# A change to a kernel

A Trainium2 kernel in raw Bass. Each change is traced through the code before it is run; then its result is given, and at the end why.

## The inputs

From the reference program:

~~~python
kernel_name = 'mk_vit_tower_d1_tok_img256_r4_ccaee5'
~~~

The reference program's inputs, by name, type and shape:

~~~text
x: float32 [4, 64, 56, 56]
L0_tok_w1: float32 [192, 64]
L0_tok_b1: float32 [192]
L0_tok_w2: float32 [64, 64]
L0_tok_b2: float32 [64]
L0_tok_pos_emb: float32 [7, 7]
L0_attn_Wq: float32 [64, 64]
L0_attn_Wk: float32 [64, 64]
L0_attn_Wv: float32 [64, 64]
L0_ffn_Wr: float32 [64, 8]
L0_ffn_br: float32 [8]
L0_ffn_W1: float32 [8, 64, 128]
L0_ffn_b1: float32 [8, 128]
L0_ffn_W2: float32 [8, 128, 64]
L0_ffn_b2: float32 [8, 64]
L0_ffn_gamma: float32 [64]
L0_ffn_beta: float32 [64]
~~~

## The kernel

This version passes the check below. Parts that the changes do not touch are left out, as marked.

~~~python
import math
import numpy as np
import concourse.bass as bass
from concourse import mybir
from contextlib import ExitStack
F32 = mybir.dt.float32
F16 = mybir.dt.float16
BF16 = mybir.dt.bfloat16
I32 = mybir.dt.int32
LOW = F16
ALU = mybir.AluOpType
ACT = mybir.ActivationFunctionType
AX = mybir.AxisListType
B, C, HT = 4, 64, 56
WS, NH = 4, 8
WT = WS * WS
NTOK = HT * HT
NW = HT // WS
NPAIR = NW * NW // 2
TILES = -(-NTOK // 128)
UT = 5
UPB = TILES // UT
UNITS = B * UPB
UP = UT * 4
UC = UP * WT
UTOK = UT * 128
HF = UTOK // 2
NE, NF = 8, 128
EPS = 1e-5
RW = HT + 2
RAWW = 6 + HT * RW + 2
KC = 512
NKC = 3
UPRIGHT = 12
REST = NTOK - 128 * UPRIGHT - KC * NKC
CAPACITY = float(math.ceil(B * NTOK * 1.25 / NE))
HEAD_ROWS = 20
C_ID, C_REP, C_HEAD, C_BLOCK, C_EDGE = 0, 128, 256, 264, 272
C_RANK = C_EDGE + TILES * WT
C_DIAG = C_RANK + NE
C_END = C_DIAG + B
# ... lines 42 to 68 left out
W_END = 595
X_W1, X_W2, X_B2, X_B1, X_B2T = 0, NF, NF + C, NF + 2 * C, NF + 2 * C + 1
X_END = NF + 2 * C + 2
def vit_tower(nc, x, wts, Wq, Wk, Wv, Wr, br, experts, gamma, beta, cst, out, tok):
    ctx = ExitStack()
    with ctx:
        def sb(name, shape, dt=F32):
            return ctx.enter_context(nc.sbuf_tensor(name, shape, dt))
        def sem(name):
            return ctx.enter_context(nc.semaphore(name))
        two = ctx.enter_context(nc.psum_tensor("banks34", [128, 1024], F32))
        bank = [two[:, 512 * (i - 3):512 * (i - 3) + 512] if i in (3, 4) else ctx.enter_context(nc.psum_tensor(f"bank{i}", [128, 512], F32)) for i in range(8)]
# ... lines 81 to 83 left out
        xv = sb("xv", [128, B * TILES, C])
        xt = sb("xt", [128, B * TILES * 128], F16)
# ... lines 86 to 100 left out
        def cut(n, dt=F32):
            words = n if dt in (F32, I32) else -(-n // 2)
            a = scr[:, at[0]:at[0] + words]
            at[0] += words
            assert at[0] <= 22300, at[0]
            return a if dt == F32 else a.bitcast(dt)
# ... lines 107 to 123 left out
        GROUP = 5
        NP = 2 * GROUP
        GROUPS = TILES // GROUP
        un = cut(UTOK)
        p32 = [cut(UTOK) for _ in range(NP)]
        qh = [cut(UTOK, F16) for _ in range(3)]
        ql = [cut(UTOK, F16) for _ in range(3)]
# ... lines 131 to 157 left out
        sc = sb("sc", [128, 4])
# ... lines 159 to 162 left out
        S = {n: sem(n) for n in (
# ... lines 164 to 187 left out
            "win_scores_ready",
            "scores_max_ready",
            "scores_shifted",
            "win_exp_ready",
            "probs_transposed",
            "probs_t_copied",
            "win_out_ready",
            "win_out_picked",
            "win_out_transposed",
            "win_out_t_copied",
            "projection_ready",
            "residual_ready",
            "variance_ready",
            "root_ready",
            "tokens_normed",
            "tokens_transposed",
            "tokens_t_copied",
            "window_phase_done",
            "glob_weights_centred",
            "glob_products_ready",
            "product_max_ready",
            "product_part_ready",
            "job_computed",
            "job_used",
            "query_high",
            "maxima_ready",
            "energies_ready",
            "exp_ready",
            "step_added",
            "sums_copied",
            "expert_input_ready",
            "expert_input_transposed",
            "expert_input_t_copied",
            "router_step_vector",
            "router_step_tensor",
            "logits_shifted",
            "router_exp_ready",
# ... lines 225 to 241 left out
            def __init__(self, eng, name):
                self.eng, self.sem, self.n = eng, S[name], 0
            def __call__(self, ins, lag=0, meanwhile=None):
                self.n += 1
                ins.then_inc(self.sem, 1)
                if meanwhile:
                    meanwhile()
                if self.n > lag:
                    self.eng.wait_ge(self.sem, self.n - lag)
            def mark(self, ins):
                self.n += 1
                ins.then_inc(self.sem, 1)
                return self.n
            def done(self, n):
                self.eng.wait_ge(self.sem, n)
        def halves(ap):
            return ap.rearrange("p (n q) -> p n q", q=WT)
        def bc(ap, shape):
            return ap.to_broadcast(shape)
        def tk(ap, c=C):
            return ap.rearrange("p (t c) -> p t c", c=c)
        def unit_tiles(u):
            return slice(u * UT, u * UT + UT)
        PAIRS = UT * NKC
        LEAD = 5
        def global_order():
            queue = [(i, n) for i in range(1, UNITS) for n in range(PAIRS)]
            def pairs(n):
                got = []
                for _ in range(min(n, len(queue))):
                    i, k = queue.pop(0)
                    got.append(("M", i, k))
                    if k == PAIRS - 1:
                        got.append(("L", i, 0))
                return got
            work = [("Q", 0, 0), ("Q", 0, 1)] + [("M", 0, n) for n in range(PAIRS)] + [("L", 0, 0)]
            work += [("Q", 1, 0), ("Q", 1, 1), ("T", 0, 0), ("T", 0, 1)]
            for g in range(UNITS * GROUPS):
                j, r = divmod(g, GROUPS)
                steps = [GROUP * r + k for k in range(GROUP)]
                work += [("E", j, k) for k in steps]
                if r == GROUPS - 1 and j + 1 < UNITS:
                    work += [("T", j + 1, 0), ("T", j + 1, 1)]
                work += [("V", j, steps[0])]
                if r == 0 and j >= 1:
                    work += [("F", j - 1, 0)]
                work += [("V", j, steps[1])]
                work += pairs(3)
                work += [("V", j, k) for k in steps[2:]]
                if g < LEAD:
                    work += pairs(1)
                if r == 2 and j + 2 < UNITS:
                    work += [("Q", j + 2, 0), ("Q", j + 2, 1)]
            return work + [("F", UNITS - 1, 0)]
        global_work = global_order()
        WRITES = {"E": 2, "M": 2, "L": 1, "Q": 1, "T": 1, "F": 1, "V": 0}
        STEP_NS = {"E": 136, "V": 270, "M": 222, "Q": 138, "T": 40, "F": 112, "L": 120}
        LAST_NS = {"E": 136, "V": 270, "M": 4, "Q": 276, "T": 140, "F": 1005, "L": 100}
        DONE_NS = {"E": 300, "V": 432, "M": 386, "Q": 300, "T": 220, "F": 275, "L": 200}
        TURN_NS = 95
        HANDOVER_NS = 56
        def norm_ns(i, n):
            r, k = divmod(n, GROUP)
            if i == 0:
                return 0
            if r == 1:
                return (715, 525, 525, 521, 120)[k]
            return {(2, GROUP - 1): 690, (3, GROUP - 1): 800}.get((r, k), 0)
        def bank_order():
            free = {k: 0 for k in (0, 1, 2, 3, 5, 6, 7)}
            pe, act, dve, last, choice = 0, 0, 0, "E", {}
            exp_end, step_end, sums, shifted = {}, {}, {}, {}
            for kind, i, n in global_work:
                wait = 0
                if kind == "V":
                    wait = max(exp_end[i, n], sums.get(i - 1, 0) if n == 0 else 0)
                elif kind == "E" and n == 0:
                    wait = shifted[i]
                    if i >= 1:
                        act = max(act, step_end[i - 1, TILES - 1] + 100) + 910
                        sums[i - 1] = act + HANDOVER_NS
                elif kind == "F" and i < UNITS - 1:
                    wait = sums[i]
                for part in range(max(WRITES[kind], 1)):
                    if kind == "V":
                        ready = wait
                    elif (kind, n) == ("T", 1):
                        k = choice[kind, i, 0, 0]
                        ready = 0
                    else:
                        k = min(free, key=lambda z: (free[z], z))
                        if (kind, i) == ("F", UNITS - 1):
                            k = 5
                        ready = max(wait, free[k])
                    if kind == "M" and part == 1:
                        pe = max(pe, ready)
                    else:
                        pe = max(pe + (STEP_NS[kind] if kind == last else STEP_NS[kind] + TURN_NS), ready) + LAST_NS[kind]
                    last, done = kind, pe + DONE_NS[kind]
                    if kind == "V":
                        step_end[i, n] = done
                        dve += norm_ns(i, n)
                        continue
                    choice[kind, i, n, part] = k
                    start = max(dve, done + 40)
                    if kind == "E":
                        g = i * TILES + n
                        start = max(act, done + 108, step_end[divmod(g - NP, TILES)] + 80 if g >= NP else 0)
                        act, end = start + 410, start + 530
                        exp_end[i, n] = end + HANDOVER_NS
# ... lines 352 to 367 left out
        job_of, njobs = {}, 0
        for kind, i, n in global_work:
# ... lines 370 to 372 left out
        STAGES = 8
        def unit_of(it, stage):
            u = it - stage
            return u if 0 <= u < UNITS else None
        def bands_needed(u):
            b, s_ = u // UPB, u % UPB
            return NW * b + min(NW, -(-UP * (s_ + 1) // (NW // 2)))
        def band_rows(u):
            s_ = u % UPB
            return list(range(8 * UT * s_ // NW, min(NW, 8 * UT * (s_ + 1) // NW)))
        def band(b, a_):
            return (out[b].rearrange("(a i b j) c -> a b i (j c)", a=NW, i=WS, b=NW)[a_],
                    tok[b].rearrange("(n i j) c -> n i (j c)", i=WS, j=WS)[a_ * NW:(a_ + 1) * NW])
        def out_bank(kind, i, n, part=0):
            return bank[bank_of[kind, i, n, part]]
        @block.sync
        def _(sp):
            def load_x(b):
                head = HEAD_ROWS if b == 0 else 0
                image = []
                for hf in range(2):
                    off = 4 * (1 - hf)
                    image.append(raw[b % 2][64 * hf:64 * hf + 64, off:off + HT * RW].rearrange("p (r c) -> p r c", c=RW))
                    if head:
                        sp.dma_start(image[hf][:, 0:head, 0:HT], x[b, :, 2:2 + head, :]).then_inc(S["image_head_loaded"], 16)
                for hf, im in enumerate(image):
                    sp.dma_start(im[:, head:HT - 2, 0:HT], x[b, :, 2 + head:HT, :]).then_inc(S[f"image_loaded{b % 2}"], 16)
                    sp.dma_start(im[:, HT - 2:HT, 0:HT], x[b, :, 0:2, :]).then_inc(S[f"image_loaded{b % 2}"], 16)
            sp.dma_start(wt[:, :], wts).then_inc(S["win_weights_loaded"], 16)
            load_x(0)
            load_x(1)
            for d, s in ((wq2, Wq), (wk2, Wk), (wv2, Wv)):
                for hf in range(2):
                    sp.dma_start(d[:, 64 * hf:64 * hf + 64], s).then_inc(S["glob_weights_loaded"], 16)
            sp.dma_start(wr[:, :], Wr).then_inc(S["glob_weights_loaded"], 16)
            sp.dma_start(brr[:, :], br.to_broadcast([B, NE])).then_inc(S["glob_weights_loaded"], 16)
            sp.dma_start(gar[:, :], gamma.to_broadcast([128, C])).then_inc(S["glob_weights_loaded"], 16)
            sp.dma_start(ber[:, :], beta.to_broadcast([128, C])).then_inc(S["glob_weights_loaded"], 16)
            for b in range(2, B):
                sp.wait_ge(S["band_ordered"], NW * (b - 1))
                load_x(b)
            sp.wait_ge(S["window_phase_done"], 1)
            sp.wait_ge(S["expert_chosen"], 2)
            for b in range(B):
                for k in range(2):
                    e = sp.value_load(chosen_at[b:b + 1, k:k + 1], min_val=0, max_val=NE - 1)
                    sp.dma_start(chosen[:, 2 * b + k, :], experts[bass.ds(e, 1)].rearrange("e p c -> p (e c)")).then_inc(S[f"expert_loaded{b}"], 16)
            def bands(u):
                sp.wait_ge(S[f"tokens_out{u % 2}"], 16 * (u // 2 + 1))
                for a_ in band_rows(u)[0::2 if u == UNITS - 1 else 1]:
                    dst, src = band(u // UPB, a_)
                    sp.dma_start(dst, src).then_inc(S["out_stored"], 16)
            for u in range(UNITS):
                sp.wait_ge(S["out_ready"], u + 1)
                dst = tok[u // UPB].rearrange("(t p) c -> p t c", p=128)[:, u % UPB * UT:u % UPB * UT + UT, :]
                sp.dma_start(dst, yo[u % 2]).then_inc(S[f"tokens_out{u % 2}"], 16)
                if 1 <= u < UNITS - 1:
                    bands(u - 1)
            bands(UNITS - 1)
            sp.wait_ge(S["out_stored"], 16 * B * NW)
        NW1 = 16
        NW2 = 16 * (6 + 4)
# ... lines 435 to 448 left out
            def wrap(b, r0=0, r1=HT):
                if r1 < HT:
                    g.wait_ge(S["image_head_loaded"], 32)
                else:
                    g.wait_ge(S[f"image_loaded{b % 2}"], 64 * (b // 2 + 1))
                rows = raw[b % 2][64:128, 0:HT * RW].rearrange("p (r c) -> p r c", c=RW)
                ch(g.tensor_copy(rows[:, r0:r1, HT:HT + 2], rows[:, r0:r1, 0:2]))
            def order(b, wi):
                band = raw[b % 2][:, 6 + wi * WS * RW:6 + (wi + 1) * WS * RW].rearrange("p (i c) -> p i c", c=RW)
                src = band[:, :, 0:56].rearrange("p i (m q) -> p m i q", q=8)[:, :, :, 0:4]
                at0 = b * UPB * UC + wi * (NW // 2) * WT
                dst = xw[:, at0:at0 + (NW // 2) * WT].rearrange("p (m i q) -> p m i q", i=WS, q=WS)
                g.tensor_copy(dst, src).then_inc(S["band_ordered"], 1)
                g.wait_ge(S["band_ordered"], NW * b + wi + 1)
            def s_shift(u):
                g.wait_ge(S["scores_max_ready"], 2 * u + 2)
                s = s1.rearrange("p (n k) -> p n k", k=WT)
                g.tensor_tensor(s, s, bc(mx.rearrange("p (n o) -> p n o", o=1), [128, UT * NH, WT]), ALU.subtract).then_inc(S["scores_shifted"], 1)
                g.wait_ge(S["scores_shifted"], u + 1)
# ... lines 468 to 483 left out
            def root(n, stats):
                var, y = (stats[:, k * UT:(k + 1) * UT] for k in (3, 4))
                g.wait_ge(S["variance_ready"], n + 1)
                g.tensor_tensor(y, var, nhalf[:, :], ALU.pow).then_inc(S["root_ready"], 1)
# ... lines 488 to 513 left out
            def add_beta(i):
                g.wait_ge(S["expert_input_ready"], i + 1)
                hu = h[:, unit_tiles(i), :]
                ch(g.tensor_tensor(hu, hu, bc(ber[:, :].rearrange("p (o c) -> p o c", o=1), [128, UT, C]), ALU.add))
# ... lines 518 to 525 left out
            def out_rest(u):
                g.wait_ge(S["out_normed"], u + 1)
                y3 = tk(y2[u % 2])
                ch(g.tensor_tensor(y3, y3, bc(gar[:, :].rearrange("p (o c) -> p o c", o=1), [128, UT, C]), ALU.mult))
                if u >= 2:
                    g.wait_ge(S[f"tokens_out{u % 2}"], 16 * (u // 2))
                g.tensor_tensor(yo[u % 2], y3, h[:, unit_tiles(u), :], ALU.add).then_inc(S["out_ready"], 1)
                g.wait_ge(S["out_ready"], u + 1)
# ... lines 534 to 538 left out
        def _(a):
# ... lines 540 to 544 left out
            def out_t_copy(u):
                a.wait_ge(S["win_out_transposed"], u + 1)
                if u >= 1:
                    a.wait_ge(S["projection_ready"], u)
                a.activation(ots, bank[7][:, 0:384], ACT.Copy).then_inc(S["win_out_t_copied"], 1)
            def place_queries(u):
                a.wait_ge(S["queries_projected"], u + 1)
                if u >= 2:
                    a.wait_ge(S["win_scores_ready"], u - 1)
                for hf in range(2):
                    r = slice(64 * hf, 64 * hf + 64)
                    a.activation(qb[u % 2][r, :, 16 * hf:16 * hf + 16], halves(bank[0][r, 0:UC]), ACT.Identity,
                                 bias=bqs[r, :], scale=float(1 / math.sqrt(C / NH))).then_inc(S["queries_placed"], 1)
            def probs_t_copy(u):
                a.wait_ge(S["probs_transposed"], u + 1)
                if u >= 1:
                    a.wait_ge(S["win_out_ready"], u)
                a.activation(pts.rearrange("p n (w k) -> p n w k", k=WT)[:, :, 0::2, :],
                             two[:, 0:UTOK].rearrange("p (n w k) -> p n w k", w=2, k=WT), ACT.Copy).then_inc(S["probs_t_copied"], 1)
            def bias_keys(u):
                a.wait_ge(S["keys_projected"], u + 1)
                if u >= 1:
                    a.wait_ge(S["key_head_masked"], 8 * u)
                a.activation(kk, bank[1][:, 0:UC], ACT.Identity, bias=bkc).then_inc(S["keys_biased"], 1)
            def win_exp(u):
                a.wait_ge(S["scores_shifted"], u + 1)
                if u >= 1:
                    a.wait_ge(S["probs_transposed"], u)
                a.activation(pn, s1, ACT.Exp).then_inc(S["win_exp_ready"], 1)
            def tokens_t_copy(u):
                a.wait_ge(S["tokens_transposed"], u + 1)
                a.activation(xt[:, u * UTOK:(u + 1) * UTOK], bank[2][:, :].bitcast(F16)[:, 0:UTOK], ACT.Copy).then_inc(S["tokens_t_copied"], 1)
            def place_values(u):
                a.wait_ge(S["values_repeated"], u + 1)
                if u >= 2:
                    a.wait_ge(S["win_out_ready"], u - 1)
                for q in range(4):
                    r = slice(32 * q, 32 * q + 32)
                    a.activation(vb[u % 2][r, :, 16 * q:16 * q + 16].rearrange("p (i n) c -> p i n c", i=2),
                                 two[r, :].rearrange("p (i n) -> p i n", i=2)[:, :, 0:UC].rearrange("p i (n c) -> p i n c", c=16), ACT.Copy).then_inc(S["values_placed"], 1)
            def copy_values(u):
                a.wait_ge(S["values_projected"], u + 1)
                if u >= 1:
                    a.wait_ge(S["values_repeated"], u)
                for odd in range(2):
                    r = slice(64 * odd, 64 * odd + 64)
                    a.activation(v2[r].rearrange("p (n k c) -> p n k c", k=2, c=8)[:, :, odd, :],
                                 bank[2][r, 0:UC].rearrange("p (n c) -> p n c", c=8), ACT.Copy).then_inc(S["values_copied"], 1)
            a.wait_ge(S["buffers_zeroed"], 1)
            a.wait_ge(S["setup_done"], 1)
            a.activation(an[0:C, :], ones[0:C, :], ACT.Copy, scale=bvc).then_inc(S["value_bias_ready"], 1)
            for it in range(UNITS + STAGES):
                for stage, work in ((3, win_exp), (7, tokens_t_copy), (1, bias_keys), (2, place_values), (1, copy_values),
# ... lines 598 to 603 left out
            def q_high(i, hf):
                if i >= 3 and hf == 0:
                    a.wait_ge(S["energies_ready"], 2 * TILES * (i - 2))
                a.wait_ge(S["job_computed"], job_of["Q", i, hf, 0] + 1)
                a.activation(qh[i % 3][:, HF * hf:HF * hf + HF], out_bank("Q", i, hf)[:, 0:HF], ACT.Copy).then_inc(S["query_high"], 1)
            def unnorm(i):
                a.wait_ge(S["step_added"], (i + 1) * TILES)
                if i >= 1:
                    a.wait_ge(S["job_computed"], job_of["F", i - 1, 0, 0] + 1)
                for hf in range(2):
                    r = slice(64 * hf, 64 * hf + 64)
                    a.activation(un[r, HF * hf:HF * hf + HF], bank[4][r, 0:HF], ACT.Copy).then_inc(S["sums_copied"], 1)
            def exponentials(i, k):
                g = i * TILES + k
                if k == 0 and i >= 1:
                    unnorm(i - 1)
                if g >= NP:
                    a.wait_ge(S["step_added"], g - NP + 1)
                for hf in range(2):
                    a.wait_ge(S["energies_ready"], 2 * g + hf + 1)
                    a.activation(p32[g % NP][:, HF * hf:HF * hf + HF], out_bank("E", i, k, hf)[:, 0:HF], ACT.Exp, scale=sc[:, 1:2]).then_inc(S["exp_ready"], 1)
            for kind, i, n in global_work:
                if kind == "Q":
                    q_high(i, n)
                elif kind == "E":
                    exponentials(i, n)
            unnorm(UNITS - 1)
            for j, (src, dst, n) in enumerate(((3, 4, NE), (3, 4, NE), (17, 18, 2))):
                a.wait_ge(S["logits_shifted"], j + 1)
                a.activation(rt[0:B, 8 * dst:8 * dst + n], rt[0:B, 8 * src:8 * src + n], ACT.Exp).then_inc(S["router_exp_ready"], 1)
            a.activation(gelu1, nhalf[:, 0:1], ACT.Gelu).then_inc(S["gelu_loaded"], 1)
            def input_t_copy(u):
                a.wait_ge(S["expert_input_transposed"], u + 1)
                if u >= 2:
                    a.wait_ge(S["hidden_sums_ready"], 4 * (u - 1))
                a.activation(xt3[u % 2], bank[0][:, 0:HF], ACT.Copy).then_inc(S["expert_input_t_copied"], 1)
            def hidden(u):
                if u >= 2:
                    a.wait_ge(S["expert_sums_ready"], u - 1)
                for k in range(2):
                    for side in range(2):
                        n = 2 * k + side
                        a.wait_ge(S["hidden_sums_ready"], 4 * u + n + 1)
                        bk_ = 2 * (u // UPB) + k
                        a.activation(hs[u % 2][k][:, HF * side:HF * side + HF], bank[2 + n][:, 0:HF], ACT.Gelu, bias=chosen[:, bk_, X_B1:X_B1 + 1])\
                            .then_inc(S["hidden_ready"], 1)
            def sums_copy(u):
                a.wait_ge(S["expert_sums_ready"], u + 1)
                a.wait_ge(S["second_weights_ready"], 3 * (u // UPB) + 3)
                if u >= 2:
                    a.wait_ge(S["expert_out_ready"], u - 1)
                a.activation(ys[u % 2], bank[1][:, 0:HF], ACT.Identity, bias=b2t[:, 2 * (u // UPB) + 1:2 * (u // UPB) + 2]).then_inc(S["expert_sums_copied"], 1)
            input_t_copy(0)
            for u in range(UNITS):
# ... lines 658 to 669 left out
        def _(t):
# ... lines 671 to 674 left out
            t.wait_ge(S["value_bias_ready"], 1)
            t.matmul(bank[7][:, 0:C], an[0:C, :], w2b[0:C, 0:C], start=True, stop=True).then_inc(S["value_bias_projected"], 1)
            def keys(u):
                t.wait_ge(S["band_ordered"], bands_needed(u))
                if u >= 1:
                    t.wait_ge(S["keys_biased"], u)
                t.matmul(bank[1][:, 0:UC], wkb, xw[:, u * UC:(u + 1) * UC], start=True, stop=True).then_inc(S["keys_projected"], 1)
            def queries(u):
                if u >= 3:
                    t.wait_ge(S["win_out_picked"], u - 2)
                t.matmul(bank[0][:, 0:UC], wqb, xw[:, u * UC:(u + 1) * UC], start=True, stop=True).then_inc(S["queries_projected"], 1)
            def values_of_unit(u):
                if u >= 1:
                    t.wait_ge(S["values_copied"], 2 * u)
                if u >= 6:
                    t.wait_ge(S["tokens_t_copied"], u - 5)
                for j in range(UT):
                    for odd in range(2):
                        l = t.matmul(bank[2][64 * odd:64 * odd + 64, C * j:C * j + C], xw[:, u * UC + 64 * j:u * UC + 64 * j + 64],
                                     wvb[:, C * odd:C * odd + C], start=True, stop=True)
                l.then_inc(S["values_projected"], 1)
            def repeat_values(u):
                t.wait_ge(S["values_copied"], 2 * u + 2)
                if u >= 2:
                    t.wait_ge(S["probs_t_copied"], u - 1)
                if u >= 1:
                    t.wait_ge(S["values_placed"], 4 * u)
                for j in range(4):
                    for q in range(4):
                        at = C_REP + 32 * j
                        l = t.matmul(bank[3 + j // 2][32 * q:32 * q + 32, j % 2 * 160:j % 2 * 160 + 160].rearrange("p (n c) -> p n c", c=16),
                                     cs[:, at:at + 32], v2.rearrange("p (n c) -> p n c", c=C)[:, :, 16 * q:16 * q + 16], start=True, stop=True)
                l.then_inc(S["values_repeated"], 1)
            def scores(u):
                t.wait_ge(S["queries_placed"], 2 * u + 2)
                t.wait_ge(S["key_head_masked"], 8 * u + 8)
                if u >= 1:
                    t.wait_ge(S["scores_max_ready"], 2 * u - 1)
                for p in range(UP):
                    tt, q = p // 4, p % 4
                    l = t.matmul(bank[5 + tt // 4][32 * q:32 * q + 32, tt % 4 * 128:tt % 4 * 128 + 128],
                                 qb[u % 2][:, p, :], km[:, p, :, :], start=True, stop=True)
                l.then_inc(S["win_scores_ready"], 1)
            def probs_turn(u):
                t.wait_ge(S["win_exp_ready"], u + 1)
                if u >= 1:
                    t.wait_ge(S["probs_t_copied"], u)
                t.wait_ge(S["values_placed"], 4 * min(u + 2, UNITS))
                for i in range(UT):
                    l = t.transpose(bank[3 + i // 4][:, i % 4 * 128:i % 4 * 128 + 128], pn[:, i * 128:i * 128 + 128], ident)
                l.then_inc(S["probs_transposed"], 1)
# ... lines 726 to 738 left out
            def out_turn(u):
                t.wait_ge(S["win_out_picked"], u + 1)
                t.wait_ge(S["residual_ready"], u + 1)
                for j in range(3):
                    l = t.transpose(bank[7][:, 128 * j:128 * j + 128], o[:, 128 * j:128 * j + 128], ident)
                l.then_inc(S["win_out_transposed"], 1)
            def project(u):
                t.wait_ge(S["win_out_t_copied"], u + 1)
                for j in range(3):
                    l = t.matmul(bank[7][:, 128 * j:128 * j + 128], ots[:, 128 * j:128 * j + 128], w2b, start=True, stop=True)
                l.then_inc(S["projection_ready"], 1)
            def tokens_turn(u):
                t.wait_ge(S["tokens_normed"], u + 1)
                t.wait_ge(S["values_copied"], 2 * min(u + 6, UNITS))
                if u >= 1:
# ... lines 754 to 762 left out
            for it in range(UNITS + STAGES):
# ... lines 764 to 768 left out
                if it == UNITS + 1:
                    t.wait_ge(S["glob_weights_centred"], 3)
                    t.matmul(bank[5][:, 0:128], wq2[:, :], wk2[:, :], start=True, stop=True).then_inc(S["glob_products_ready"], 1)
                    t.transpose(bank[5][:, 128:192], wv2[:, :], cs[0:64, C_ID:C_ID + 64]).then_inc(S["glob_products_ready"], 1)
                elif it == UNITS + 2:
                    t.wait_ge(S["product_max_ready"], 1)
                    t.matmul(bank[6][0:1, 0:128], sc[:, 0:1], ident, start=True, stop=True).then_inc(S["glob_products_ready"], 1)
                elif it == UNITS + 3:
                    t.wait_ge(S["product_max_ready"], 2)
                    t.matmul(bank[6][:, 128:129], ones[0:1, :], sc[0:1, 3:4], start=True, stop=True).then_inc(S["glob_products_ready"], 1)
            t.wait_ge(S["product_part_ready"], 3)
            t.wait_ge(S["window_phase_done"], 1)
            t.wait_ge(S["tokens_t_copied"], UNITS)
            last_exp, last_use = {}, {}
            def freed(kind, i, n, part=0):
                k = bank_of[kind, i, n, part]
                if (kind, n) == ("T", 1):
                    last_use[k] = job_of[kind, i, n, part] + 1
                    return bank[k]
                if last_exp.get(k):
                    t.wait_ge(S["exp_ready"], last_exp[k])
                if last_use.get(k):
                    t.wait_ge(S["job_used"], last_use[k])
                last_exp[k], last_use[k] = (2 * (i * TILES + n) + part + 1, 0) if kind == "E" else (0, job_of[kind, i, n, part] + 1)
                return bank[k]
            def q_proj(i, hf):
                bk_ = freed("Q", i, hf)
                c0 = i * UTOK + hf * HF
                for j in range(3):
                    l = t.matmul(bk_[:, 0:HF], a3[:, j, :], xt[:, c0:c0 + HF], start=j == 0, stop=j == 2)
                l.then_inc(S["job_computed"], 1)
            def q_max(i, n):
                tt, kc = n // NKC, n % NKC
                if n == 0:
                    t.wait_ge(S["query_high"], 2 * i + 2)
                pair = [freed("M", i, n, side) for side in range(2)]
                for side in range(2):
                    r = slice(64 * side, 64 * side + 64)
                    c0 = (i // UPB * TILES + UPRIGHT * side) * 128 + kc * KC
                    t.matmul(pair[side][:, 0:KC], qh[i % 3][r, tt * 128:tt * 128 + 128], xt[r, c0:c0 + KC], start=True, stop=True).then_inc(S["job_computed"], 1)
            def q_max_rest(i):
                bk_ = freed("L", i, 0)
                c0 = (i // UPB * TILES + UPRIGHT) * 128 + NKC * KC
                for tt in range(UT):
                    l = t.matmul(bk_[:, REST * tt:REST * tt + REST], qh[i % 3][64:128, tt * 128:tt * 128 + 128], xt[64:128, c0:c0 + REST], start=True, stop=True)
                l.then_inc(S["job_computed"], 1)
            def max_rows(i, hf):
                t.wait_ge(S["maxima_ready"], i + 1)
                bk_ = freed("T", i, hf)
                r = slice(32 + 64 * hf, 64 + 64 * hf)
                for c0 in (0, 128, 256):
                    lo = hf * HF + c0
                    n = min(128, HF - c0)
                    while n > 0:
                        tt, p0 = lo // 128, lo % 128
                        m = min(n, 128 - p0)
                        l = t.matmul(bk_[r, lo - hf * HF:lo - hf * HF + m], zm[:, tt, 32:64], id16[:, p0:p0 + m], start=True, stop=True)
                        lo += m
                        n -= m
                l.then_inc(S["job_computed"], 1)
            def finish(i):
                t.wait_ge(S["sums_copied"], 2 * i + 2)
                bk_ = freed("F", i, 0)
                for j in range(UT):
                    l = t.matmul(bk_[:, 66 * j:66 * j + 66], un[:, 128 * j:128 * j + 128], wvx[:, :], start=True, stop=True)
                l.then_inc(S["job_computed"], 1)
            def energies(i, k):
                if k == 0:
                    t.wait_ge(S["job_used"], job_of["T", i, 1, 0] + 1)
                kt = i // UPB * TILES + k
                for hf in range(2):
                    bk_ = freed("E", i, k, hf)
                    for j, q in enumerate((qh, ql)):
                        l = t.matmul(bk_[:, 0:HF], xt[:, kt * 128:kt * 128 + 128], q[i % 3][:, HF * hf:HF * hf + HF], start=j == 0, stop=j == 1)
                    l.then_inc(S["energies_ready"], 1)
            def values(i, k):
                s = i * TILES + k
                kt = i // UPB * TILES + k
                if k == 0 and i >= 1:
                    t.wait_ge(S["sums_copied"], 2 * i)
                t.wait_ge(S["exp_ready"], 2 * s + 2)
                for hf in range(2):
                    l = t.matmul(bank[4][64 * hf:64 * hf + 64, 0:HF], xv[:, kt, :], p32[s % NP][:, HF * hf:HF * hf + HF], start=k == 0, stop=k == TILES - 1)
                l.then_inc(S["step_added"], 1)
            for kind, i, n in global_work:
                if kind == "E":
                    energies(i, n)
                elif kind == "V":
                    values(i, n)
                elif kind == "M":
                    q_max(i, n)
                elif kind == "L":
                    q_max_rest(i)
                elif kind == "Q":
                    q_proj(i, n)
                elif kind == "T":
                    max_rows(i, n)
                else:
                    finish(i)
            def keep_warm(bk_, n):
                for _ in range(n):
                    t.matmul(bk_[:, 0:HF], xt[:, 0:128], xt[:, 0:HF], start=True, stop=True)
            t.wait_ge(S["exp_ready"], 2 * UNITS * TILES)
            t.wait_ge(S["expert_input_ready"], UNITS - 1)
            for b in range(B - 1):
                t.matmul(bank[4][0:64, 384 + b:385 + b], acc3[:, b, :], ones[:, 0:1], start=True, stop=True)
            for i in range(TILES):
                if i == TILES - UT:
# ... lines 877 to 880 left out
            t.wait_ge(S["router_step_vector"], 1)
            t.matmul(bank[6][0:B, 16:16 + NE], acc3t[0:64, :], wr[:, :], start=True, stop=True).then_inc(S["router_step_tensor"], 1)
            keep_warm(bank[2], 8)
            t.wait_ge(S["router_step_vector"], 2)
            t.matmul(bank[6][0:B, 32:32 + NE], ones[0:B, 0:B], rt[0:B, 0:NE], start=True, stop=True).then_inc(S["router_step_tensor"], 1)
            keep_warm(bank[2], 36)
            t.wait_ge(S["router_step_vector"], 3)
            t.matmul(bank[6][:, 64:64 + 2 * B], ones[0:B, :], gates[0:B, :], start=True, stop=True).then_inc(S["router_step_tensor"], 1)
            def turn(u):
                if u >= 1:
                    t.wait_ge(S["expert_input_t_copied"], u)
                for j in range(2):
                    pair = x3[:, u * UT + 2 * j:u * UT + 2 * j + 2, :].rearrange("p t c -> p (t c)")
                    t.transpose(bank[0][:, 128 * j:128 * j + 128], pair, ident)
                for side in range(2):
                    r = slice(64 * side, 64 * side + 64)
                    l = t.matmul(bank[0][r, 256:HF], x3[r, u * UT + 4, :], cs[r, C_ID + 64 * side:C_ID + 64 * side + 64], start=True, stop=True)
                l.then_inc(S["expert_input_transposed"], 1)
            def first(u):
                t.wait_ge(S["expert_input_t_copied"], u + 1)
                if u % UPB == 0:
                    t.wait_ge(S[f"expert_loaded{u // UPB}"], 32)
                for k in range(2):
                    for side in range(2):
                        n = 2 * k + side
                        if u >= 1:
                            t.wait_ge(S["hidden_ready"], 4 * (u - 1) + n + 1)
                        r = slice(64 * side, 64 * side + 64)
                        t.matmul(bank[2 + n][:, 0:HF], chosen[r, 2 * (u // UPB) + k, X_W1:X_W1 + NF], xt3[u % 2][r, :], start=True, stop=True).then_inc(S["hidden_sums_ready"], 1)
            def second(u):
                if u % UPB == 0:
                    t.wait_ge(S["second_weights_ready"], 3 * (u // UPB) + 3)
                if u >= 1:
                    t.wait_ge(S["expert_sums_copied"], u)
                t.wait_ge(S["hidden_ready"], 4 * u + 4)
                for k in range(2):
                    for side in range(2):
                        l = t.matmul(bank[1][64 * side:64 * side + 64, 0:HF], w2s[:, 2 * (u // UPB) + k, :], hs[u % 2][k][:, HF * side:HF * side + HF],
                                     start=k == 0, stop=k == 1)
                l.then_inc(S["expert_sums_ready"], 1)
            def turn_back(u):
                t.wait_ge(S["expert_sums_copied"], u + 1)
                if u >= 2:
                    t.wait_ge(S["expert_out_read"], u - 1)
                for j in range(2):
                    t.transpose(bank[6 + u % 2][:, 128 * j:128 * j + 128], ys[u % 2][:, 128 * j:128 * j + 128], ident)
                for side in range(2):
                    r = slice(64 * side, 64 * side + 64)
                    l = t.matmul(bank[6 + u % 2][r, 256:HF], ys[u % 2][r, 256:HF], cs[r, C_ID + 64 * side:C_ID + 64 * side + 64], start=True, stop=True)
                l.then_inc(S["expert_out_ready"], 1)
# ... lines 931 to 943 left out
        def _(v_):
            v = v_
            ch = Chain(v, "vector_chain")
            NORM = 6
# ... lines 948 to 971 left out
            def split(src, dst, n):
                ch(v.tensor_copy(dst[:, :, 0:n], src[:, :, 0:n]))
                return v.tensor_tensor(dst[:, :, C:C + n], src[:, :, 0:n], dst[:, :, 0:n], ALU.subtract)
            def centre_weights():
                v.wait_ge(S["glob_weights_loaded"], NW2)
                for wgt in (wq2, wk2, wv2):
                    for hf in (1, 0):
                        l = v.tensor_scalar(wgt[:, 64 * hf:64 * hf + 64], wgt[:, 64 * hf:64 * hf + 64], wgt[:, 63:64], None, ALU.subtract)
                        if hf:
                            ch(l)
                    l.then_inc(S["glob_weights_centred"], 1)
            def product_max():
                v.wait_ge(S["glob_products_ready"], 2)
                ch(v.tensor_copy(wvx[:, 0:64], bank[5][:, 128:192]))
                ch(v.tensor_tensor(wvx[:, 64:66], cs[:, C_ID + 63:C_ID + 65], cs[:, C_ID + 127:C_ID + 129], ALU.add))
                ch(v.tensor_copy(an[:, :], bank[5][:, 0:128]))
                v.tensor_reduce(sc[:, 0:1], an[:, :], AX.X, ALU.max, apply_absolute_value=True).then_inc(S["product_max_ready"], 1)
                v.wait_ge(S["band_ordered"], 3 * NW)
                ch(v.memset(un, 0.0))
            def product_top():
                v.wait_ge(S["glob_products_ready"], 3)
                ch(v.tensor_reduce(sc[0:1, 3:4], bank[6][0:1, 0:128], AX.X, ALU.max))
                v.tensor_scalar(sc[0:1, 3:4], sc[0:1, 3:4], 1e-30, None, ALU.max).then_inc(S["product_max_ready"], 1)
            def product_parts():
                v.wait_ge(S["glob_products_ready"], 4)
                ch(v.tensor_copy(sc[:, 1:2], bank[6][:, 128:129]))
                ch(v.reciprocal(sc[:, 2:3], sc[:, 1:2]))
                ch(v.tensor_scalar(an[:, :], an[:, :], sc[:, 2:3], None, ALU.mult))
                for j in range(3):
                    v.tensor_copy(a3[:, j, :], an[:, :]).then_inc(S["product_part_ready"], 1)
                    if j < 2:
                        v.wait_ge(S["product_part_ready"], j + 1)
                        ch(v.tensor_tensor(an[:, :], an[:, :], a3[:, j, :], ALU.subtract))
# ... lines 1005 to 1021 left out
            def biased_scores(u):
# ... lines 1023 to 1037 left out
                return part
            def score_max(u, part):
                v.wait_ge(S["vector_chain"], part)
                v.wait_ge(S["scores_max_ready"], 2 * u + 1)
                v.tensor_reduce(mx, s1.rearrange("p (n k) -> p n k", k=WT), AX.X, ALU.max).then_inc(S["scores_max_ready"], 1)
            def residual(u):
                v.wait_ge(S["projection_ready"], u + 1)
                hu = h[:, unit_tiles(u), :]
                v.tensor_tensor(hu, bank[7][:, 0:UT * C].rearrange("p (t c) -> p t c", c=C),
                                bc(b2r.rearrange("p (o c) -> p o c", o=1), [128, UT, C]), ALU.add).then_inc(S["residual_ready"], 1)
            def out_scale(u):
                v.wait_ge(S["win_out_ready"], u + 1)
                sums = bank[0][:, 0:UT * (C + NH)].rearrange("p (t c) -> p t c", c=C + NH)
                return ch.mark(v.reciprocal(tk(rden, NH), sums[:, :, C:C + NH]))
            def normed_out(u, scaled):
                sums = bank[0][:, 0:UT * (C + NH)].rearrange("p (t c) -> p t c", c=C + NH)
                if u >= 1:
                    v.wait_ge(S["win_out_transposed"], u)
                ch.done(scaled)
                v.tensor_tensor(o[:, 0:UT * C].rearrange("p (t h d) -> p t h d", h=NH, d=8), sums[:, :, 0:C].rearrange("p t (h d) -> p t h d", d=8),
                                bc(rden.rearrange("p (t h o) -> p t h o", h=NH, o=1), [128, UT, NH, 8]), ALU.mult).then_inc(S["win_out_picked"], 1)
            def low_tokens(u):
                v.wait_ge(S["tokens_high"], u + 1)
                xvu = xv[:, unit_tiles(u), 0:63]
                v.tensor_tensor(xnu[:, :, C:C + 63], xvu, xnu[:, :, 0:63], ALU.subtract).then_inc(S["tokens_normed"], 1)
            def head_key(u, hh):
                v.tensor_scalar(km[:, :, hh, :], halves(kk), cs[:, C_HEAD + hh:C_HEAD + hh + 1], None, ALU.mult).then_inc(S["key_head_masked"], 1)
# ... lines 1065 to 1068 left out
                def masks(h0):
                    if uk is not None:
                        if h0 == 0:
                            v.wait_ge(S["keys_biased"], uk + 1)
                            if uk >= 1:
                                v.wait_ge(S["win_scores_ready"], uk)
                        for hh in range(h0, h0 + 2):
                            head_key(uk, hh)
# ... lines 1077 to 1125 left out
            def q_low(i, hf):
                v.wait_ge(S["query_high"], 2 * i + hf + 1)
                c = slice(HF * hf, HF * hf + HF)
                v.tensor_tensor(ql[i % 3][:, c], out_bank("Q", i, hf)[:, 0:HF], qh[i % 3][:, c], ALU.subtract).then_inc(S["job_used"], 1)
            def k_max(i, n, side):
                v.wait_ge(S["job_computed"], job_of["M", i, n, side] + 1)
                if n == 0 and side == 0 and i >= 2:
                    v.wait_ge(S["maxima_ready"], i - 1)
                k = 2 * (n % NKC) + side
                v.tensor_reduce(mxk[i % 2][:, n // NKC, k:k + 1], out_bank("M", i, n, side)[:, 0:KC], AX.X, ALU.max).then_inc(S["job_used"], 1)
            def k_max_rest(i):
                v.wait_ge(S["job_computed"], job_of["L", i, 0, 0] + 1)
                v.tensor_reduce(mxk[i % 2][:, :, 2 * NKC:2 * NKC + 1], out_bank("L", i, 0)[:, 0:UT * REST].rearrange("p (t k) -> p t k", k=REST), AX.X, ALU.max)\
                    .then_inc(S["job_used"], 1)
            def q_shift(i, n):
                v.wait_ge(S["job_computed"], job_of["T", i, n, 0] + 1)
                c = slice(HF * n, HF * n + HF)
                v.tensor_tensor(qh[i % 3][32:64, c], out_bank("T", i, n)[32 + 64 * n:64 + 64 * n, 0:HF], qh[i % 3][32:64, c], ALU.add).then_inc(S["job_used"], 1)
            def top(i):
                v.wait_ge(S["job_used"], job_of["L", i, 0, 0] + 1)
                if i >= 1:
                    v.wait_ge(S["job_computed"], job_of["T", i - 1, 1, 0] + 1)
                ch(v.tensor_reduce(mq, mxk[i % 2], AX.X, ALU.max))
                v.tensor_scalar(zm[:, :, 63:64], mq.rearrange("p (t o) -> p t o", o=1), -1.0, None, ALU.mult).then_inc(S["maxima_ready"], 1)
            def close(i):
                v.wait_ge(S["job_computed"], job_of["F", i, 0, 0] + 1)
                pr = out_bank("F", i, 0)[:, 0:66 * UT].rearrange("p (t c) -> p t c", c=66)
                a3_ = tk(att)
                ch(v.reciprocal(rd.rearrange("p (t o) -> p t o", o=1), pr[:, :, 64:65]))
                ch(v.tensor_scalar(rd, rd, float(C) ** -0.5, None, ALU.mult))
                l = v.tensor_tensor(a3_, pr[:, :, 0:C], bc(rd.rearrange("p (t o) -> p t o", o=1), [128, UT, C]), ALU.mult)
                l.then_inc(S["job_used"], 1)
                v.wait_ge(S["job_used"], job_of["F", i, 0, 0] + 1)
                hu = h[:, unit_tiles(i), :]
                ch(v.tensor_tensor(hu, hu, a3_, ALU.add))
            def close_norm(i, j):
                norm_stage(UNITS + i, j, h[:, unit_tiles(i), :], x3[:, unit_tiles(i), :], i % UPB == UPB - 1, S["expert_input_ready"])
            def image_sums(i):
                b = i // UPB
                v.wait_ge(S["expert_input_ready"], i + 1)
                dst = ln_q[:, 0:C] if i % UPB else acc3[:, b, :]
                ch(v.tensor_reduce(dst, x3[:, unit_tiles(i), :].rearrange("p t c -> p c t"), AX.X, ALU.add))
                if i % UPB:
                    ch(v.tensor_tensor(acc3[:, b, :], acc3[:, b, :], dst, ALU.add))
# ... lines 1170 to 1195 left out
            R = lambda j, n=NE: rt[0:B, 8 * j:8 * j + n]
            ch(v.tensor_tensor(R(1), bank[6][0:B, 16:16 + NE], brr[:, :], ALU.add))
            def softmax(src, dst, k):
                ch(v.tensor_reduce(R(2, 1), src, AX.X, ALU.max))
                v.tensor_scalar(R(3), src, R(2, 1), None, ALU.subtract).then_inc(S["logits_shifted"], 1)
                v.wait_ge(S["router_exp_ready"], k)
                ch(v.tensor_reduce(R(5, 1), R(4), AX.X, ALU.add))
                ch(v.reciprocal(R(6, 1), R(5, 1)))
                return v.tensor_scalar(dst, R(4), R(6, 1), None, ALU.mult)
# ... lines 1205 to 1230 left out
            def weigh(b):
                v.wait_ge(S[f"expert_loaded{b}"], 32)
                w = chosen[:, 2 * b:2 * b + 2, X_W2:X_W2 + 2 * C].rearrange("p n (w c) -> p n w c", c=C)
                ch(v.tensor_reduce(expert_mean.rearrange("p (n w) -> p n w", w=2), w, AX.X, ALU.add))
                ch(v.tensor_scalar(expert_mean, expert_mean, 1.0 / C, None, ALU.mult))
                for k in range(2):
                    n = 2 * b + k
                    gt = gate[:, n:n + 1]
                    v.tensor_scalar(w2s[:, n, :], chosen[:, n, X_W2:X_W2 + C], expert_mean[:, 2 * k:2 * k + 1], gt, ALU.subtract, ALU.mult).then_inc(S["second_weights_ready"], 1)
                    ch(v.tensor_scalar(b2t[:, n:n + 1], chosen[:, n, X_B2T:X_B2T + 1], expert_mean[:, 2 * k + 1:2 * k + 2], gt, ALU.subtract, ALU.mult))
                v.tensor_tensor(b2t[:, 2 * b + 1:2 * b + 2], b2t[:, 2 * b:2 * b + 1], b2t[:, 2 * b + 1:2 * b + 2], ALU.add).then_inc(S["second_weights_ready"], 1)
            weigh(0)
            def norm_tail(u):
                y = ln_s3[u % 2][:, 4 * UT:5 * UT]
                v.wait_ge(S["root_ready"], 2 * UNITS + u + 1)
                if u >= 2:
                    v.wait_ge(S["out_ready"], u - 1)
                v.tensor_tensor(tk(y2[u % 2]), tk(ln_c3[u % 2]), bc(y.rearrange("p (t o) -> p t o", o=1), [128, UT, C]), ALU.mult)\
                    .then_inc(S["out_normed"], 1)
# ... lines 1250 to 1273 left out
_W = ["x", "wts", "Wq", "Wk", "Wv", "Wr", "br", "experts", "gamma", "beta", "cst"]
def kernel(**i):
# ... lines 1276 to 1282 left out
    for hf in range(2):
# ... lines 1284 to 1295 left out
    for hf in range(2):
# ... lines 1297 to 1300 left out
    experts[:, :, X_B2T] = np.tile(a["L0_ffn_b2"], (1, 2))
# ... lines 1302 to 1307 left out
    for name in _W:
        arrays[f"in_{name}"] = np.ascontiguousarray(given[name])
        args.append(nc.dram_tensor(f"in_{name}", arrays[f"in_{name}"].shape, mybir.dt.from_np(arrays[f"in_{name}"].dtype), kind="ExternalInput").ap())
    args.append(nc.dram_tensor("out", (B, NTOK, C), F32, kind="ExternalOutput").ap())
    args.append(nc.dram_tensor("tokens", (B, TILES * 128, C), F32, kind="Internal").ap())
# ... lines 1313 to 1316 left out
~~~

## The check

Each version is built for the chip and then run in the instruction-level simulator with its race detector on. The run must end, and the outputs must be finite and agree with the reference within bounds. A version can fail by a data race, a semaphore race, a deadlock, NaN or inf, wrong values, a read of memory that it has not written, or a refusal by the build. The simulator fills memory that was never written with NaN and refuses most reads of bytes that still belong to an earlier tile. The race detector takes semaphore waits and drains, with what follows from them, as order. Queue order serves between TensorE's matmuls and transposes, except in the row-tile case below; on another engine it does not order a compute instruction's write after an earlier compute instruction's read, whatever the distance. It also counts as data races, when nothing orders them, two engines on one PSUM bank and 32-partition quadrant, reads included; two matmuls from different row tiles of one tiling mode into one bank and quadrant; and two Pool instructions in which different Q7 cores both read or both write the same 16 partitions, the cores being counted from each operand's start partition. A wait on an engine's compute instruction covers its earlier compute instructions. Most reads of SBUF or PSUM bytes last written under another tensor's name are refused, padding included.

## Change 1, to the kernel above

~~~diff
--- before.py
+++ after.py
@@ -203,6 +203,7 @@
             "tokens_transposed",
             "tokens_t_copied",
             "window_phase_done",
+            "last_values_doubled",
             "glob_weights_centred",
             "glob_products_ready",
             "product_max_ready",
@@ -294,6 +295,8 @@
                     work += [("Q", j + 2, 0), ("Q", j + 2, 1)]
             return work + [("F", UNITS - 1, 0)]
         global_work = global_order()
+        def writes(kind, n):
+            return 1 if (kind, n) == ("E", TILES - 1) else WRITES[kind]
         WRITES = {"E": 2, "M": 2, "L": 1, "Q": 1, "T": 1, "F": 1, "V": 0}
         STEP_NS = {"E": 136, "V": 270, "M": 222, "Q": 138, "T": 40, "F": 112, "L": 120}
         LAST_NS = {"E": 136, "V": 270, "M": 4, "Q": 276, "T": 140, "F": 1005, "L": 100}
@@ -322,7 +325,7 @@
                         sums[i - 1] = act + HANDOVER_NS
                 elif kind == "F" and i < UNITS - 1:
                     wait = sums[i]
-                for part in range(max(WRITES[kind], 1)):
+                for part in range(max(writes(kind, n), 1)):
                     if kind == "V":
                         ready = wait
                     elif (kind, n) == ("T", 1):
@@ -411,6 +414,10 @@
             for b in range(2, B):
                 sp.wait_ge(S["band_ordered"], NW * (b - 1))
                 load_x(b)
+            for b in range(B):
+                sp.wait_ge(S["tokens_normed"], (b + 1) * UPB)
+                last = (b + 1) * TILES - 1
+                sp.dma_start(xv[64:128, last, :], xv[0:64, last, :]).then_inc(S["last_values_doubled"], 16)
             sp.wait_ge(S["window_phase_done"], 1)
             sp.wait_ge(S["expert_chosen"], 2)
             for b in range(B):
@@ -619,6 +626,10 @@
                     unnorm(i - 1)
                 if g >= NP:
                     a.wait_ge(S["step_added"], g - NP + 1)
+                if k == TILES - 1:
+                    a.wait_ge(S["energies_ready"], 2 * g + 2)
+                    a.activation(p32[g % NP][:, 0:HF], out_bank("E", i, k)[:, 0:HF], ACT.Exp, scale=sc[:, 1:2]).then_inc(S["exp_ready"], 2)
+                    return
                 for hf in range(2):
                     a.wait_ge(S["energies_ready"], 2 * g + hf + 1)
                     a.activation(p32[g % NP][:, HF * hf:HF * hf + HF], out_bank("E", i, k, hf)[:, 0:HF], ACT.Exp, scale=sc[:, 1:2]).then_inc(S["exp_ready"], 1)
@@ -789,7 +800,7 @@
                     t.wait_ge(S["exp_ready"], last_exp[k])
                 if last_use.get(k):
                     t.wait_ge(S["job_used"], last_use[k])
-                last_exp[k], last_use[k] = (2 * (i * TILES + n) + part + 1, 0) if kind == "E" else (0, job_of[kind, i, n, part] + 1)
+                last_exp[k], last_use[k] = (2 * (i * TILES + n) + 3 - writes("E", n) + part, 0) if kind == "E" else (0, job_of[kind, i, n, part] + 1)
                 return bank[k]
             def q_proj(i, hf):
                 bk_ = freed("Q", i, hf)
@@ -836,6 +847,13 @@
                 if k == 0:
                     t.wait_ge(S["job_used"], job_of["T", i, 1, 0] + 1)
                 kt = i // UPB * TILES + k
+                if k == TILES - 1:
+                    bk_ = freed("E", i, k, 0)
+                    for j, q in enumerate((qh, ql)):
+                        for hf in range(2):
+                            l = t.matmul(bk_[64 * hf:64 * hf + 64, 0:HF], xt[:, kt * 128:kt * 128 + 64], q[i % 3][:, HF * hf:HF * hf + HF], start=j == 0, stop=j == 1)
+                    l.then_inc(S["energies_ready"], 2)
+                    return
                 for hf in range(2):
                     bk_ = freed("E", i, k, hf)
                     for j, q in enumerate((qh, ql)):
@@ -847,6 +865,13 @@
                 if k == 0 and i >= 1:
                     t.wait_ge(S["sums_copied"], 2 * i)
                 t.wait_ge(S["exp_ready"], 2 * s + 2)
+                if k == TILES - 1:
+                    t.wait_ge(S["last_values_doubled"], 16 * (i // UPB + 1))
+                    for hf in range(2):
+                        r = slice(64 * hf, 64 * hf + 64)
+                        l = t.matmul(bank[4][r, 0:HF], xv[r, kt, :], p32[s % NP][r, 0:HF], start=False, stop=True)
+                    l.then_inc(S["step_added"], 1)
+                    return
                 for hf in range(2):
                     l = t.matmul(bank[4][64 * hf:64 * hf + 64, 0:HF], xv[:, kt, :], p32[s % NP][:, HF * hf:HF * hf + HF], start=k == 0, stop=k == TILES - 1)
                 l.then_inc(S["step_added"], 1)
~~~

### Trace

1. The hunks in order.
   - Semaphore list: adds `last_values_doubled`.
   - `writes(kind, n)`: gives E at n = TILES-1 one PSUM write, not two.
   - `bank_order`: uses it in the part loop.
   - SP: four DMAs copy `xv[0:64, last, :]` to `xv[64:128, last, :]` after `tokens_normed`, all on one semaphore.
   - `exponentials`: last step is one ACTIVATE over 128 partitions by 320 columns, `exp_ready` +2.
   - `freed`: changes the `last_exp` count.
   - `energies`: last step is four 64-column matmuls into one bank, `energies_ready` +2.
   - `values`: last step waits for the copy, then two K=64 matmuls into bank 4, `step_added` +1.

2. Sizes. NTOK = 3136 and TILES = 25, so tile 24 of an image holds 3136 - 3072 = 64 real tokens in partitions 0..63. UT = 5, UPB = 5, UNITS = 20, HF = 320. `last` is 24, 49, 74, 99, and `kt` for k = 24 is the same number for each image. `xv` has 100 tiles, so every index is inside. 320 fp32 is 1280 bytes, within one 2 KiB bank.

3. Does the energy group lose its partial sum? The order is (qh, half 0), (qh, half 1), (ql, half 0), (ql, half 1). Half 0 writes partitions 0..63 and half 1 writes 64..127. The Trainium skill's PSUM page says `first_mm` clears bits only in the quadrants written, so the second start leaves quadrants 0 and 1 alone. Both ql matmuls then add. K is 128 throughout, so these are column tiles, not different row tiles. This closes.

4. Are the counts of `energies_ready` and `exp_ready` kept? Before unit 0's step 24 each stands at 48; the +2 makes 50 = 2*24 + 2. Unit 10's step 24 has g = 274 and ends at 550; the last has g = 499 and ends at 1000, which meets `2 * UNITS * TILES`. `freed` stores 2g + 3 - 1 + 0 = 2g + 2 for the last step and 2g + 1 + part otherwise. A +2 on a compute instruction is unusual: the skill's overview lists compute increments as 1. Nothing printed shows a refusal, so it remains a small doubt.

5. Banks: `choice` for ("E", i, 24, 1) no longer exists. The ACT and PE branches return before asking for part 1, so no printed lookup needs it. `bank_order` is partly left out, so its hidden lines are not judged. `writes` names `WRITES`, which is assigned before `bank_order` runs.

6. The value product: half 0 takes `xv[0:64]` and `p32[0:64]`, half 1 takes partitions 64..127 of both. The start partitions match, and the outputs go to partitions 0..63 and 64..127 of bank 4. Do different row tiles collide? They share the bank, but hold separate quadrants, so the collision rule is not met. `start=False` adds on bits set by steps 0..23. The exponentials of half 1's queries lie in `p32[64:128, 0:320]`, exactly what is read. `un` then reads bank 4 only after `step_added` reaches (i+1)*25. This closes.

7. Writers of the source rows: the copy for image b waits for `tokens_normed >= 5(b+1)`. `low_tokens` increments that after its own read of `xv` in both partition halves, so the overwrite of rows 64..127 follows that read. The writer of the token columns sits in left-out lines; `low_tokens` itself depends on `tokens_high`, so normalised rows precede it. Partitions come from dim 0, 64 rows each side, legal for a DMA. The four waits come after `load_x(2)` and `load_x(3)` on SP and need only window-phase work, so no printed cycle appears.

8. Now the completion of the copies. SP executes:
   `sp.wait_ge(S["tokens_normed"], (b + 1) * UPB)`
   `sp.dma_start(...).then_inc(S["last_values_doubled"], 16)`
   for b = 0, 1, 2, 3. Does anything make SP wait for copy 0 before issuing copy 1? The wait between them is on `tokens_normed`, raised by VectorE from `low_tokens`, and that path does not read `last_values_doubled`. So copies 0 and 1, and likewise 2 and 3, may be in flight together as far as the ordering goes.

9. TensorE waits with `t.wait_ge(S["last_values_doubled"], 16 * (i // UPB + 1))`: 16 for units 0..4, 32 for 5..9, 48 for 10..14, 64 for 15..19. At unit 0, k = 24, the queue has passed `window_phase_done` and `tokens_t_copied` at 20, the latter following `tokens_normed` for all units. So all four copies may already be issued, giving up to 64 increments with none ordered against the threshold 16. Copy 1, 2 or 3 can meet it while copy 0 is unfinished.

10. Could same-queue order close it? The Trainium skill's DMA page says completion is not FIFO per issuing engine, and that two in-flight DMAs sharing one semaphore can pass a wait before the earlier data lands; it asks for one semaphore per in-flight slot. Time elapsed between images makes the bad case unlikely on a schedule, but is not a wait. Could another wait imply the copies landed? No other printed line waits on this semaphore, and here no other printed wait ahead of TensorE's read implies that the copy landed.

11. Comparison with neighbouring semaphores: `glob_weights_loaded` and `out_stored` are waited on at their totals; `expert_loaded{b}` is separate per image; `tokens_out{u % 2}` alternates by parity with waits before reuse. The new intermediate thresholds 16, 32 and 48 lack such a guard. Only 64, the total, is sound.

12. Ranking. The semaphore shared by four copies not ordered with one another is met at TensorE's wait for 16 in unit 0, and it holds from the code whatever the timing. The unordered read of `xv[64:128, 24, :]` follows from it as a secondary effect. The +2 increment is a weaker build doubt. Arithmetic, banks and row tiles close. The forecast is a semaphore race at `last_values_doubled`.

Verdict before the run: it fails with a semaphore race (chance of passing: 10 in 100).

### Result

The version failed with a semaphore race.

~~~text
SemaphoreRace: PE (I-7508) waits for semaphore $145 last_values_doubled >= 16, which can be met by SP (I-84) (incremented it to 16) and also by SP (I-90) (incremented it to 64): on hardware the wait may pass after either.
~~~

## Trying a fix

Step 9 found this: PE's `last_values_doubled >= 16` is met by SP (I-84), which reaches 16, or by SP (I-90), which reaches 64. Steps 1 to 3 of 16 share the slip. One wait for the total `16 * B` counts every copy and needs no new semaphore.

~~~diff
--- before.py
+++ after.py
@@ -867,5 +867,5 @@
                 t.wait_ge(S["exp_ready"], 2 * s + 2)
                 if k == TILES - 1:
-                    t.wait_ge(S["last_values_doubled"], 16 * (i // UPB + 1))
+                    t.wait_ge(S["last_values_doubled"], 16 * B)
                     for hf in range(2):
                         r = slice(64 * hf, 64 * hf + 64)
~~~

At 64 every increment is counted, so no other copy can stand in for a missing one. A deadlock is not expected: SP issues all copies after `tokens_normed` reaches 20, and TensorE has already waited for `tokens_t_copied` at 20, which follows it. The remaining risk is a second fault hidden so far: left-out accesses to rows 64 to 127 of `xv`, or the K=64 matmuls that add onto K=128 sums in bank 4. That risk is moderate. Chance of passing: 77 in 100.

The patched version passed the check.

The run confirms that a wait at the total passes the check; the patched version was not run on a chip. The patch cures the fault. It gives up the per-image release: image 0's last value step now also waits for the copies of images 1 to 3. The forecast's "SP issues all copies after `tokens_normed` reaches 20" is false: the copies wait for 5, 10, 15 and 20, and only the last needs 20.

## Why change 1 failed

The message reports a wait for at least 16 that another copy's increments can also meet. Such a wait races when an increment that it does not count is ordered neither after the wait nor after the increments that it counts. Here nothing orders the increments of copies 1 to 3 after those of copy 0, or after TensorE's wait. Before the change there was no copy, and the last value step read rows of `xv` whose writer, in left-out lines, step 7 places before `tokens_normed`; TensorE's wait for `tokens_t_copied` at 20 covers that count.

A chip can be harmed too: copies overlapping could let TensorE read old bytes in `xv[64:128, last, :]`. The spacing by `tokens_normed` makes that unlikely in practice (not run).

The trace in hindsight. The forecast was right for the right cause. Steps 8 to 10 decided it, and they hold.

Step 4's doubt over the +2 increments is settled for the build and simulator, since the patched version keeps them; a chip was not run. The secondary effect in step 12, the read of `xv` not ordered after its copy, is the same fault and is gone in the patched version. Step 5 rested on `bank_order`, partly left out, and step 7 on the writer of the token columns, whose lines are not printed; the pass bears them out as far as the check goes.

To carry over. When a change puts several DMAs on one semaphore and waits at intermediate multiples of 16, check that each later copy is issued only after the earlier copies have completed or after the wait in question has passed. Otherwise wait for the total, or give each copy its own semaphore. A wait on the copies' input does none of these unless it follows from the earlier copies' completion or from the wait in question.
